# A change to a kernel

A Trainium2 kernel in raw Bass. Each change is traced through the code before it is run; then its result is given, and at the end why.

## The inputs

From the reference program:

~~~python
kernel_name = 'mk_adj_resnorm_d1_adj_r2_4d28b4'
_drawn_inputs = setup_inputs
def setup_inputs(seed: int=0):
    np.random.seed(seed)
    _w = jnp.asarray
    def _rec_inputs():
        import jax
        import jax.numpy as jnp
        _gk = jax.random.key(seed)
        x = -0.0002928 + 1 * jax.random.normal(jax.random.fold_in(_gk, 1), (8, 1024, 256), jnp.float32)
        _a = jax.random.bernoulli(jax.random.fold_in(_gk, 2), 0.0078125, (8, 1024, 1024))
        adj = _a
        return (x, adj)
    x, adj = _rec_inputs()
    def _L0_gnn_setup():
        import jax, jax.numpy as jnp
        import numpy as np
        QUERY_DIM = 256
        HEADS = 4
        DIM_HEAD = 64
        INNER = HEADS * DIM_HEAD
        B, N = (4, 1024)
        key = jax.random.key(seed)
        ks = jax.random.split(key, 6)
        s = 1.0 / np.sqrt(QUERY_DIM)
        x = jax.random.normal(ks[0], (B, N, QUERY_DIM), dtype=jnp.float32)
        adjacency_mask = jax.random.randint(ks[1], (B, N, N), 0, 2) > 0
        Wq = jax.random.normal(ks[2], (QUERY_DIM, INNER), dtype=jnp.float32) * s
        Wk = jax.random.normal(ks[3], (QUERY_DIM, INNER), dtype=jnp.float32) * s
        Wv = jax.random.normal(ks[4], (QUERY_DIM, INNER), dtype=jnp.float32) * s
        Wo = jax.random.normal(ks[5], (INNER, QUERY_DIM), dtype=jnp.float32) * (1.0 / np.sqrt(INNER))
        bo = jnp.zeros((QUERY_DIM,), dtype=jnp.float32)
        return {'x': x, 'adjacency_mask': adjacency_mask, 'Wq': Wq, 'Wk': Wk, 'Wv': Wv, 'Wo': Wo, 'bo': bo}
    _L0_gnn_all = _L0_gnn_setup()
    _L0_gnn_in = {k: v for k, v in _L0_gnn_all.items() if k in ('Wq', 'Wk', 'Wv', 'Wo', 'bo')}
    del _L0_gnn_all
    return {'x': x, 'adj': adj, 'L0_gnn_Wq': _L0_gnn_in['Wq'], 'L0_gnn_Wk': _L0_gnn_in['Wk'], 'L0_gnn_Wv': _L0_gnn_in['Wv'], 'L0_gnn_Wo': _L0_gnn_in['Wo'], 'L0_gnn_bo': _L0_gnn_in['bo']}
def setup_inputs(seed=0):
    import zlib
    import numpy as np
    out = dict(_drawn_inputs(seed))
    spreads = {'L0_gnn_bo': (0.0, 0.1)}
    factors = {}
    for name, (base, spread) in spreads.items():
        noise = np.random.default_rng([zlib.crc32(name.encode()), seed]).standard_normal(out[name].shape)
        drawn = base * np.exp(spread * noise) if base else spread * noise
        out[name] = jnp.asarray(drawn.astype(out[name].dtype))
    for name, factor in factors.items():
        out[name] = (out[name] * factor).astype(out[name].dtype)
    return out
~~~

## The kernel

This version passes the check below. Parts that the changes do not touch are left out, as marked.

~~~python
from contextlib import ExitStack
import concourse.bass as bass
from concourse import mybir
F32 = mybir.dt.float32
F32R = mybir.dt.float32r
BF16 = mybir.dt.bfloat16
U8 = mybir.dt.uint8
ALU = mybir.AluOpType
ACT = mybir.ActivationFunctionType
AX_X = mybir.AxisListType.X
P = 128
HALF = 512
COLUMNS = (slice(0, 64), slice(64, 128))
BIG = 2.0 ** 80
BATCHES = 8
EPS = 1e-5
def phase_order(pp, first=False, last=False):
    extra = {
        0: {0: [("prj", 0)], 1: [("prj", 1)], 2: [("v", 3), ("split", 0)], 3: [("prj", 2)], 4: [("prj", 3)], 5: [("o", 0)],
            6: [("o", 1), ("conv", 0)], 7: [("o", 2)]},
        1: {0: [("prj", 0), ("split", 1)], 1: [("o", 3), ("conv", 1)], 2: [("prj", 1)], 3: [("prj", 2), ("dev", 0), ("conv", 2)],
            4: [("prj", 3), ("dev", 1)], 5: [("v", 0), ("scale", 0)], 6: [("v", 1), ("scale", 2), ("scale", 4)],
            7: [("v", 2), ("scale", 6), ("conv", 3)]},
    }[pp]
    after = {0: {0: [("norm", 0)], 4: [("norm", 1)], 6: [("st", 0)]},
             1: {0: [("norm", 0)], 1: [("st", 1), ("st", 2)], 2: [("agg", 0)], 3: [("st", 3)], 4: [("norm", 1), ("agg", 1)]}}[pp]
# ... lines 27 to 29 left out
        after = {}
    if last and pp == 1:
        extra = {0: [("o", 3)], 2: [("dev", 0), ("dev", 1)], 4: [("scale", 0), ("scale", 2)], 5: [("scale", 4), ("scale", 6)]}
        after = {0: [("norm", 0)], 1: [("st", 1), ("st", 2)], 2: [("st", 3), ("agg", 0), ("agg", 1)], 4: [("norm", 1)]}
    blocks = []
    for n in range(8):
        order = [("mt", 0)] if first and n == 0 else []
        attention = [("att", n - 1)] if n else [("att_before", 7)]
        if last and pp == 1 and n == 7:
            order += [("s", (n, 0)), ("s", (n, 1))] + attention
        elif n % 4 == 3:
            order += [("max", (n, 0)), ("max", (n, 1))] + attention + [("s", (n, 0)), ("s", (n, 1)), ("mt", n // 4 + 1)]
        else:
            order += [("max", (n, 0)), ("s", (n, 0)), ("s", (n, 1)), ("max", (n, 1))] + attention
        order += after.get(n, [])
        if n % 4 == 1:
            order.append(("l", 0 if n > 4 else 1))
        order += extra.get(n, [])
        if n % 4 == 2:
            order.append(("newton", 0 if n > 4 else 1))
        blocks.append(order)
    return blocks
ORDERS = [phase_order(0), phase_order(1)]
FIRST_ORDER = phase_order(0, first=True)
LAST_ORDERS = [phase_order(0, last=True), phase_order(1, last=True)]
def blocks_of(b, pp):
    if b == pp == 0:
        return FIRST_ORDER
    return (LAST_ORDERS if b == BATCHES - 1 else ORDERS)[pp]
def steps_of(b, pp):
    return [step for block in blocks_of(b, pp) for step in block]
PROLOGUE = [("prj", 0), ("prj", 1), ("max", (4, 0)), ("keep", 0), ("keep", 1), ("conv", 1), ("max", (5, 0)), ("prj", 2), ("keep", 2), ("max", (6, 0)),
            ("max", (7, 0)), ("prj", 3), ("keep", 3), ("max", (4, 1)), ("max", (5, 1)), ("conv", 2), ("v", 0), ("max", (6, 1)),
            ("v", 1), ("max", (7, 1)), ("v", 2)]
FIRST_MAXIMA = [(n - 4, a) for kind, (n, a) in [step for step in PROLOGUE if step[0] == "max"]]
UNITS = ((0, 0), (1, 0), (1, 1), (0, 1))
BANKS_OF = {"s": 2, "max": 2, "prj": 1, "mt": 1, "v": 1, "o": 1, "l": 1}
class BankRing:
    def __init__(self, banks):
        self.banks, self.n, self.held = banks, 0, [None] * len(banks)
    def skip(self, kind):
        self.n += BANKS_OF.get(kind, 0)
    def take(self, kind, idx, b, pp):
        got = []
        for part in range(BANKS_OF[kind]):
            k = self.n % len(self.banks)
            got.append((self.banks[k], self.held[k]))
            self.held[k] = (kind, (*idx, part) if BANKS_OF[kind] == 2 else idx, b, pp)
            self.n += 1
        return got
def masked_attention_residual_norm(nc, xt, x, adj, adjt, wq, wk, wv, wo, bo, out):
    B, N, D = x.shape
    H = 4
    DH = D // H
    PAIRS = H // 2
    T = N // P
    KT = D // P
    SCALE = DH ** -0.5
    RING = 4
    WARM = 9
# ... lines 90 to 96 left out
    with ExitStack() as ctx:
        def sb(name, shape, dt=F32):
            return ctx.enter_context(nc.sbuf_tensor(name, shape, dt))
        def psum(name, shape):
            return ctx.enter_context(nc.psum_tensor(name, shape, F32))
        def sem(name):
            return ctx.enter_context(nc.semaphore(name))
# ... lines 104 to 116 left out
        x_parts = [sb(f"x_{part}", [P, KT, N], F32R) for part in ("hi", "lo")]
        w_parts = [[sb(f"w{n}_{part}", [P, KT, D], F32R) for part in ("hi", "lo")] for n in ("q", "k", "v")]
        adj_u8 = [sb(f"adj_u8_{i}", [P, 2, N], U8) for i in range(3)]
        mask_n = sb("mask_n", [P, T, N], BF16)
        mask_t = sb("mask_t", [P, T, N], U8)
        staged = [sb(f"staged{i}", [P, 4, N], F32R) for i in range(2)]
        hi = [[t[:, 0], t[:, 2]] for t in staged]
        lo = [[t[:, 1], t[:, 3]] for t in staged]
        plain = sb("plain", [P, 2, N])
        v_sb = sb("v_sb", [P, T, D])
        probs = [sb(f"probs{i}", [P, 2, 2, HALF]) for i in range(RING)]
        psums = sb("psums", [P, 2, 2, HALF])
        ot = sb("ot", [P, PAIRS, N])
        sums = sb("sums", [P, N])
        rsum = sb("rsum", [P, N])
        y = sb("y", [P, T, D])
        mx = sb("mx", [P, T, 2, 2])
        m = sb("m", [P, P])
        stats = sb("stats", [P, T, 6])
        mv = sb("mv", [P, T, 2])
        near = sb("near", [P, T])
        var = sb("var", [P, T])
        newton_t = sb("newton_t", [P, T])
        rstd = sb("rstd", [P, T])
        shift = sb("shift", [P, T])
        all_banks = [psum(f"ps{i}", [P, HALF]) for i in range(6)]
        ot_ps = psum("ot_ps", [P, 2, HALF])
        names = ("wq_in wk_in wv_in wo_in bias_in xt_first wq2_in wk2_in xt0_in xt1_in adj_in0 adj_in1 adj_in2 mask0_in mask1_in mask2_in mask3_in x0_in x1_in out0_st out1_st w_pool "
                 "ident_set const_set sel_set st_full pv_done max_full mt_full prj_full prj_out v_full l_full o_full "
                 "masked max_red m_done mrow_done lo_done n_done half_done l_copied r_near newton y_sum y_stat y_aggr "
                 "pair_done xh_done xl_done wh_done wl_done y_rstd y_tail tail_done y_done p_ready hi_done v_ready conv near_done sum_done xb_done")
        S = {n: sem(n) for n in names.split()}
        w_in = [S["wq_in"], S["wk_in"], S["wv_in"], S["wo_in"]]
        xt_in = [S["xt0_in"], S["xt1_in"]]
        adj_in = [S[f"adj_in{i}"] for i in range(3)]
        mask_in = [S[f"mask{c}_in"] for c in range(4)]
        x_in, out_st = [S["x0_in"], S["x1_in"]], [S["out0_st"], S["out1_st"]]
        def n_unit(s, n, a, h):
            return s * 32 + (4 * n + 2 * a + h + 1)
        def n_tile(s, n):
            return s * T + (n + 1)
        def n_max(s, i, a, h):
            if s == 0 and i < T // 2:
                return 2 * FIRST_MAXIMA.index((i, a)) + h + 1
            return s * 32 + (4 * i + 2 * a + h + 1)
        def n_half(s, f):
            return s * 2 + (f + 1)
        def n_sum(s, n):
            return s * 14 + (n // 4) * 7 + (n % 4) * 2 + 1
        def n_prj(s, k):
            return s * 4 + (k + 1)
        def n_four(b, c):
            return b * 4 + (c + 1)
        def max_of(s, n):
            return s + n // 4, (n + 4) % T
        def block_before(s, n):
            return (s, n - RING) if n >= RING else (s - 1, n - RING + T)
# ... lines 174 to 186 left out
            if kind == "l":
                return S["l_copied"], n_half(s - idx, idx)
            return S["y_sum"], n_four(b - 1, idx)
        def present(kind, idx, pp, first, last):
            if kind == "prj":
                return not last or pp == 0
            if kind == "mt":
                return not (last and pp == 1 and idx == 2)
            if kind == "max":
                return not (last and pp == 1 and idx[0] >= T // 2)
            if kind == "v":
                return not (last and pp == 1)
            if kind in ("att_before", "norm") or kind in ("l", "newton") and idx == 1:
                return not (first and pp == 0)
            if kind == "split":
                return not last
            if kind in ("o", "st", "agg", "dev", "scale"):
                return not first
            return True
        def drive(body):
            for b in range(B):
                body(b, b % 2, b == 0, b == B - 1)
        block = ctx.enter_context(nc.Block())
        @block.sync
        def _(sp):
            def load_adj(b, c):
                n = n_four(b, c) - 1
                if n >= 3:
                    sp.wait_ge(S["conv"], n - 2)
                sp.dma_start(adj_u8[n % 3][:], adj_v[b, c]).then_inc(adj_in[n % 3], 16)
            def load_mask(b, c):
                if b > 0:
                    sp.wait_ge(S["masked"], n_unit(b * 2 - 1, 4 + c, 1, 1))
                sp.dma_start(mask_t[:, 2 * c:2 * c + 2], adjt_v[b, c]).then_inc(mask_in[c], 16)
            def load_xt(b, f):
                if b == 1:
                    sp.wait_ge(S["prj_full"], n_prj(1, 2 * f + 1))
                    sp.wait_ge(S["v_full"], n_four(0, 2 * f + 1))
                elif b > 1:
                    sp.wait_ge(S["xl_done"], n_half(b - 2, f))
                fs = slice(f * HALF, (f + 1) * HALF)
                sp.dma_start(xt_sb[:, :, fs], xt_v[b][:, :, fs]).then_inc(xt_in[f], 16)
            def store(b, f):
                sp.wait_ge(S["y_done"], b * T + (T // 2) * (f + 1))
                h = slice(f * T // 2, (f + 1) * T // 2)
                sp.dma_start(out_v[b][:, h], y[:, h]).then_inc(out_st[f], 16)
            def load_x(b, f):
                if b > 0:
                    store(b - 1, f)
                    sp.wait_ge(out_st[f], b * 16)
                h = slice(f * T // 2, (f + 1) * T // 2)
                sp.dma_start(y[:, h], x_v[b][:, h]).then_inc(x_in[f], 16)
# ... lines 239 to 287 left out
        def _(pe):
            ring = BankRing(all_banks)
            def take(kind, idx, b, pp):
                banks = []
                for bank, before in ring.take(kind, idx, b, pp):
                    if before is not None:
                        pe.wait_ge(*bank_free(*before))
                    banks.append(bank)
                return banks
            def scores(s, n, a, banks):
# ... lines 298 to 301 left out
                for keys, queries in ((hi[r][1], hi[r][0]), (hi[r][1], lo[r][0]), (lo[r][1], hi[r][0])):
                    for h in range(2):
                        own = slice(h * DH, (h + 1) * DH)
                        nc.tensor.matmul(banks[h][:], keys[own, js], queries[own, fs], start=keys is hi[r][1] and queries is hi[r][0],
                                         stop=False)
                if n % 4 == 0 and a == 0:
                    pe.wait_ge(S["mrow_done"], n_half(s, f))
                for h in range(2):
                    own = slice(h * DH, (h + 1) * DH)
                    nc.tensor.matmul(banks[h][:], sel[own], mrow[own], start=False, stop=True).then_inc(S["st_full"], 1)
            def attend_tile(s, n, a):
                pp, j, f = s % 2, 2 * (n % 4) + a, n // 4
                if j == 0 and s > 0:
                    pe.wait_ge(S["n_done"], n_half(s - 1, f))
                if a == 0 and pp == 0 and f == 0:
                    pe.wait_ge(S["v_ready"], n_four(s // 2, n))
                pe.wait_ge(S["p_ready"], n_unit(s, n, a, 1))
                for h in range(2):
                    c = (pp * 2 + h) * DH
                    last = nc.tensor.matmul(ot_ps[h * DH:(h + 1) * DH, f], v_sb[:, j, c:c + DH], probs[n % RING][:, h, a],
                                            start=(j == 0), stop=(j == T - 1))
                return last
            def attend(s, n):
                attend_tile(s, n, 0)
                attend_tile(s, n, 1).then_inc(S["pv_done"], 1)
            def maxima(s, i, a, banks):
                r = s % 2
                if i == 0:
                    pe.wait_ge(S["hi_done"], n_prj(s, 1 + a))
                if i == T // 2:
                    pe.wait_ge(S["hi_done"], n_prj(s, 3))
                for h in range(2):
                    own = slice(h * DH, (h + 1) * DH)
                    nc.tensor.matmul(banks[h][:], hi[r][0][own, i * P:(i + 1) * P], hi[r][1][own, a * HALF:(a + 1) * HALF],
                                     start=True, stop=True).then_inc(S["max_full"], 1)
            def rows(s, f, bank):
                pe.wait_ge(S["m_done"], n_half(s, f) * 2)
                nc.tensor.matmul(bank[:, 0:P], m[:], ident[:], start=True, stop=True).then_inc(S["mt_full"], 1)
            def first_project(pp, k, bank, late=None):
                which, f = UNITS[k]
                for kt in range(KT):
                    if kt and late is not None:
                        pe.wait_ge(late, 16)
                    for half in COLUMNS:
                        last = nc.tensor.matmul(bank[half], w_sb[which][:, kt, pp * P + half.start:pp * P + half.stop],
                                                xt_sb[:, kt, f * HALF:(f + 1) * HALF], start=(kt == 0), stop=(kt == KT - 1))
                last.then_inc(S["prj_full"], 1)
            def project(b, pp, k, bank):
                which, f = UNITS[k]
# ... lines 351 to 354 left out
                for weights, tokens in ((wh, xh), (wl, xh), (wh, xl)):
                    if tokens is xl:
                        pe.wait_ge(S["xl_done"], n_half(b - 1, f))
                    for kt in range(KT):
                        last = nc.tensor.matmul(bank[:], weights[:, kt, pp * P:(pp + 1) * P], tokens[:, kt, f * HALF:(f + 1) * HALF],
                                                start=weights is wh and tokens is xh and kt == 0, stop=tokens is xl and kt == KT - 1)
                last.then_inc(S["prj_full"], 1)
            def values(c, bank):
                xh, xl = x_parts
                wh, wl = w_parts[2]
                terms = ((xh, wh), (xh, wl), (xl, wh))
                for t in range(2):
                    j = 2 * c + t
                    for n, (tokens, weights) in enumerate(terms):
                        for kt in range(KT):
                            last = nc.tensor.matmul(bank[:, t * D:(t + 1) * D], tokens[:, kt, j * P:(j + 1) * P], weights[:, kt, :],
                                                    start=(n == kt == 0), stop=(n == 2 and kt == KT - 1))
                last.then_inc(S["v_full"], 1)
            def first_values(c, bank):
                for t in range(2):
                    j = 2 * c + t
                    for kt in range(KT):
                        for half in COLUMNS:
                            last = nc.tensor.matmul(bank[half, t * D:(t + 1) * D], xt_sb[:, kt, j * P + half.start:j * P + half.stop],
                                                    w_sb[2][:, kt, :], start=(kt == 0), stop=(kt == KT - 1))
                last.then_inc(S["v_full"], 1)
            def row_sums(s, f, bank):
                pe.wait_ge(S["sum_done"], n_sum(s, 4 * f + 3))
                for h in range(2):
                    last = nc.tensor.matmul(bank[h * DH:(h + 1) * DH, :], ones[:], psums[:, h, f], start=True, stop=True)
                last.then_inc(S["l_full"], 1)
            def output(c, bank):
                for t in range(2):
                    i = 2 * c + t
                    for kt in range(KT):
                        for half in COLUMNS:
                            last = nc.tensor.matmul(bank[half, t * D:(t + 1) * D], ot[:, kt, i * P + half.start:i * P + half.stop],
                                                    w_sb[3][:, kt, :], start=(kt == 0), stop=(kt == KT - 1))
                last.then_inc(S["o_full"], 1)
            def body(b, par, first, last):
                for pp in range(2):
                    s = b * 2 + pp
                    for kind, idx in steps_of(b, pp):
# ... lines 398 to 406 left out
                        if kind == "o":
                            pe.wait_ge(S["n_done"], n_half(b * 2 - 1, idx // 2))
                        banks = take(kind, idx, b, pp)
                        if kind == "s":
# ... lines 411 to 444 left out
                elif kind == "v":
                    if idx == 0:
                        pe.wait_ge(S["wv_in"], 16)
                    first_values(idx, banks[0])
                else:
                    maxima(0, idx[0] - 4, idx[1], banks)
            pe.wait_ge(S["wo_in"], 16)
            pe.wait_ge(S["ident_set"], 1)
            pe.wait_ge(S["const_set"], 5)
            pe.wait_ge(S["sel_set"], 6)
            drive(body)
            end = 2 * B - 1
            pe.wait_ge(S["n_done"], n_half(end, 0))
            sums_at = [ot_ps[:, 0, 0:HALF // 2], take("l", 1, B, 0)[0][:, 0:HALF // 2]]
            def add_sums(part, start=False, stop=False):
                for c in range(2):
                    for h in range(2):
                        last = nc.tensor.matmul(sums_at[c][h * DH:(h + 1) * DH], ones[:], part[:, h, c * HALF // 2:(c + 1) * HALF // 2],
                                                start=start, stop=stop)
                    if stop:
                        last.then_inc(S["l_full"], 1)
            attend_tile(end, T - 1, 0)
            add_sums(probs[(T - 1) % RING][:, :, 0], start=True)
            pe.wait_ge(S["p_ready"], n_unit(end, T - 1, 1, 1))
            add_sums(probs[(T - 1) % RING][:, :, 1])
            bank, = take("o", 0, B, 0)
            output(0, bank)
            pe.wait_ge(S["sum_done"], n_sum(end, 5))
            add_sums(psums[:, :, 1])
            pe.wait_ge(S["pair_done"], 1)
            add_sums(psums[:, :, 0], stop=True)
            attend_tile(end, T - 1, 1).then_inc(S["pv_done"], 1)
            for c in range(1, 4):
                bank, = take("o", c, B, 0)
                if c > 1:
                    pe.wait_ge(S["half_done"], 2 * (c - 1))
                output(c, bank)
        @block.vector
        def _(dve):
            ring = BankRing(all_banks)
            def mask(s, n, a, banks):
                j, f = 2 * (n % 4) + a, n // 4
                if s % 2 == 0 and f == 0 and a == 0:
                    dve.wait_ge(mask_in[n], 16 * (s // 2 + 1))
                for h in range(2):
                    dve.wait_ge(S["st_full"], n_unit(s, n, a, h))
                    nc.vector.scalar_tensor_tensor(out=banks[h][:], in0=mask_t[:, j, f * HALF:(f + 1) * HALF], scalar=-1.0, in1=banks[h][:],
                                                   op0=ALU.add, op1=ALU.add).then_inc(S["masked"], 1)
            def sum_pair():
                both = probs[6 % RING]
                dve.wait_ge(S["l_full"], n_half(2 * B - 1, 0))
                nc.vector.tensor_tensor(out=psums[:, :, 0], in0=both[:, :, 0], in1=both[:, :, 1], op=ALU.add).then_inc(S["pair_done"], 1)
            def maxima(s, i, a, banks):
                if a == 0:
                    if i % 2 == 0:
                        dve.wait_ge(S["conv"], n_four(s // 2, i // 2))
                for h in range(2):
                    dve.wait_ge(S["max_full"], n_max(s, i, a, h))
                    nc.vector.tensor_tensor_reduce(
                        out=banks[h][:], in0=banks[h][:], in1=mask_n[:, i, a * HALF:(a + 1) * HALF], scale=1.0,
                        scalar=-3.0e38, op0=ALU.add, op1=ALU.max, accum_out=mx[:, i, h, a:a + 1]).then_inc(S["max_red"], 1)
                if i % 4 == 3 and a == 1:
                    f = i // 4
                    dve.wait_ge(S["max_red"], n_max(s, i, 1, 1))
                    if s + f > 0:
                        dve.wait_ge(S["mt_full"], n_half(s, f) - 1)
                    for at in (0, DH):
                        nc.vector.tensor_reduce(m[:, at:at + T], mx[:, 4 * f:4 * f + 4], AX_X, ALU.max).then_inc(S["m_done"], 1)
            def rows(s, f, bank):
                dve.wait_ge(S["mt_full"], n_half(s, f))
                rows = slice(0, DH + T)
                nc.vector.tensor_tensor(out=mrow[rows].rearrange("p (t q) -> p t q", q=P),
                                        in0=bank[rows, 0:P].rearrange("p (a q) -> p a q", a=1).to_broadcast([DH + T, T // 2, P]),
                                        in1=place[rows].to_broadcast([DH + T, T // 2, P]),
                                        op=ALU.mult).then_inc(S["mrow_done"], 1)
            def normalise(s, f):
                fs = slice(f * HALF, (f + 1) * HALF)
                dve.wait_ge(S["pv_done"], n_tile(s, 4 * f + 3))
                if s >= 2:
                    dve.wait_ge(S["o_full"], n_four(s // 2 - 1, 2 * f + 1))
                dve.wait_ge(S["newton"], n_half(s, f) * 3)
                nc.vector.tensor_tensor(out=ot[:, s % 2, fs], in0=ot_ps[:, f], in1=rsum[:, fs], op=ALU.mult).then_inc(S["n_done"], 1)
            def residual(b, c, bank):
                dve.wait_ge(S["xb_done"], b * 2 + c // 2 + 1)
                dve.wait_ge(S["o_full"], n_four(b, c))
                ys = y[:, 2 * c:2 * c + 2, :]
                nc.vector.tensor_tensor(out=ys, in0=bank[:].rearrange("p (t d) -> p t d", t=2), in1=ys,
                                        op=ALU.add).then_inc(S["y_sum"], 1)
            def statistics(b, c):
                dve.wait_ge(S["y_sum"], n_four(b, c))
                for t in range(2 * c, 2 * c + 2):
                    nc.vector.bn_stats(stats[:, t, :], y[:, t, :]).then_inc(S["y_stat"], 1)
            def aggregate(b, tiles):
                dve.wait_ge(S["y_stat"], b * T + tiles.stop)
                for t in range(T)[tiles]:
                    nc.vector.bn_aggr(mv[:, t, :], stats[:, t, :]).then_inc(S["y_aggr"], 1)
            def finish(tiles, count):
                def link(n):
                    dve.wait_ge(S["y_tail"], count * 4 + n)
                v, r, t = var[:, tiles], near[:, tiles], newton_t[:, tiles]
                nc.vector.tensor_scalar(v, mv[:, tiles, 1], EPS, None, ALU.add).then_inc(S["y_tail"], 1)
                dve.wait_ge(S["near_done"], 4 * B + 2 * count)
                nc.vector.tensor_tensor(out=t, in0=r, in1=r, op=ALU.mult).then_inc(S["y_tail"], 1)
                link(2)
                nc.vector.scalar_tensor_tensor(out=t, in0=t, scalar=-0.5, in1=v, op0=ALU.mult, op1=ALU.mult).then_inc(S["y_tail"], 1)
                link(3)
                nc.vector.scalar_tensor_tensor(out=rstd[:, tiles], in0=t, scalar=1.5, in1=r, op0=ALU.add, op1=ALU.mult).then_inc(S["y_tail"], 1)
                link(4)
            def scale(tiles):
                for t in range(T)[tiles]:
                    nc.vector.tensor_scalar(y[:, t, :], y[:, t, :], mv[:, t, 0:1], rstd[:, t:t + 1],
                                            ALU.subtract, ALU.mult).then_inc(S["tail_done"], 1)
            def body(b, par, first, last):
                for pp in range(2):
                    s = b * 2 + pp
                    for kind, idx in steps_of(b, pp):
# ... lines 561 to 579 left out
                        elif kind == "agg":
                            aggregate(b - 1, slice(idx * T // 2, (idx + 1) * T // 2))
            dve.wait_ge(S["ident_set"], 1)
            dve.wait_ge(S["const_set"], 5)
            by_head = [ident[:, 0:T].rearrange("p (t h) -> p t h", h=2), ident[:, DH:DH + T].rearrange("p (t h) -> p t h", h=2)]
            nc.vector.tensor_tensor(out=sel_t[:], in0=by_head[0][:, :, 0], in1=by_head[1][:, :, 1], op=ALU.add).then_inc(S["sel_set"], 1)
            nc.vector.tensor_tensor(out=place_t[:], in0=by_head[0], in1=by_head[1], op=ALU.add).then_inc(S["sel_set"], 1)
            dve.wait_ge(S["sel_set"], 2)
            nc.vector.tensor_reduce(sel_col[:], sel_t[:], AX_X, ALU.add).then_inc(S["sel_set"], 1)
            nc.vector.tensor_reduce(place[:], place_t[:], AX_X, ALU.add).then_inc(S["sel_set"], 1)
            dve.wait_ge(S["sel_set"], 4)
            nc.vector.tensor_copy(sel[:], sel_col[:].to_broadcast([P, P])).then_inc(S["sel_set"], 1)
            nc.vector.tensor_scalar(place[:], place[:], -1.0, None, ALU.mult).then_inc(S["sel_set"], 1)
            dve.wait_ge(S["sel_set"], 6)
            for kind, idx in PROLOGUE:
                if kind not in BANKS_OF:
                    continue
                banks = [bank for bank, _ in ring.take(kind, idx, -1, 1)]
                if kind == "max":
                    maxima(0, idx[0] - 4, idx[1], banks)
            drive(body)
            ring.take("l", 1, B, 0)
            out_banks = [ring.take("o", c, B, 0)[0][0] for c in range(4)]
            residual(B - 1, 0, out_banks[0])
            statistics(B - 1, 0)
            quarters = [slice(HALF, HALF + HALF // 2), slice(HALF + HALF // 2, N)]
            dve.wait_ge(S["l_full"], n_half(2 * B - 1, 1))
            nc.vector.reciprocal(rsum[:, quarters[0]], ot_ps[:, 0, 0:HALF // 2]).then_inc(S["half_done"], 1)
            dve.wait_ge(S["half_done"], 1)
            dve.wait_ge(S["pv_done"], n_tile(2 * B - 1, T - 1))
            dve.wait_ge(S["o_full"], n_four(B - 2, 3))
            nc.vector.tensor_tensor(out=ot[:, 1, quarters[0]], in0=ot_ps[:, 1, 0:HALF // 2], in1=rsum[:, quarters[0]],
                                    op=ALU.mult).then_inc(S["half_done"], 1)
            residual(B - 1, 1, out_banks[1])
            dve.wait_ge(S["newton"], 4 * B * 3)
            nc.vector.tensor_tensor(out=ot[:, 1, quarters[1]], in0=ot_ps[:, 1, HALF // 2:HALF], in1=rsum[:, quarters[1]],
                                    op=ALU.mult).then_inc(S["half_done"], 2)
            for c in range(1, 4):
                if c > 1:
                    residual(B - 1, c, out_banks[c])
                statistics(B - 1, c)
                aggregate(B - 1, slice(0, 4) if c == 1 else slice(2 * c, 2 * c + 2))
            for c in range(2):
                tiles = slice(T // 2 + 2 * c, T // 2 + 2 * c + 2)
                finish(tiles, c)
                scale(tiles)
        @block.scalar
        def _(act):
            ring = BankRing(all_banks)
            def convert(b, c):
                n = n_four(b, c) - 1
                act.wait_ge(adj_in[n % 3], 16 * (n // 3 + 1))
                if b > 0:
                    act.wait_ge(S["max_red"], n_max(b * 2 - 1, 2 * c + 1, 1, 1))
                nc.scalar.activation(mask_n[:, 2 * c:2 * c + 2, :], adj_u8[n % 3][:], ACT.Copy, bias=-1.0, scale=1.0).then_inc(S["conv"], 1)
            def exp(s, n, a, banks):
                if a == 0 and s * T + n >= RING:
                    before = block_before(s, n)
                    act.wait_ge(S["pv_done"], n_tile(*before))
                    act.wait_ge(S["sum_done"], n_sum(*before))
                for h in range(2):
                    act.wait_ge(S["masked"], n_unit(s, n, a, h))
                    nc.scalar.activation(probs[n % RING][:, h, a], banks[h][:], ACT.Exp, scale=SCALE * BIG).then_inc(S["p_ready"], 1)
            def split_tokens(b, f):
                fs = slice(f * HALF, (f + 1) * HALF)
                act.wait_ge(xt_in[f], 16 * b + 16)
                if b > 1:
                    act.wait_ge(S["prj_full"], n_prj(b * 2 - 1, 2 * f + 1))
                    act.wait_ge(S["v_full"], n_four(b - 1, 2 * f + 1))
                nc.scalar.copy(x_parts[0][:, :, fs], xt_sb[:, :, fs]).then_inc(S["xh_done"], 1)
            def split_weights():
                for n, late in enumerate(("wq2_in", "wk2_in", "wv_in")):
                    act.wait_ge(S[late], 16)
                    nc.scalar.copy(w_parts[n][0][:], w_sb[n][:]).then_inc(S["wh_done"], 1)
            def complement(count, queries):
                act.wait_ge(S["newton"], count * 3 - 2)
                nc.scalar.activation(sums[:, queries], sums[:, queries], ACT.Identity, bias=two[:, 0:1], scale=-1.0).then_inc(S["newton"], 1)
            def near_reciprocal(count, queries):
                nc.scalar.activation(rsum[:, queries], sums[:, queries], ACT.Ln).then_inc(S["r_near"], 1)
                act.wait_ge(S["r_near"], count * 2 - 1)
                nc.scalar.activation(rsum[:, queries], rsum[:, queries], ACT.Exp, scale=-1.0).then_inc(S["r_near"], 1)
            def high_part(s, k, bank):
                which, f = UNITS[k]
                act.wait_ge(S["prj_full"], n_prj(s, k))
                nc.scalar.activation(hi[s % 2][which][:, f * HALF:(f + 1) * HALF], bank[:], ACT.Copy,
                                     scale=1.0 if which else 1.0 / BIG).then_inc(S["hi_done"], 1)
            def rounded_part(s, k):
                which, f = UNITS[k]
                fs = slice(f * HALF, (f + 1) * HALF)
                act.wait_ge(S["prj_out"], n_prj(s, k))
                nc.scalar.copy(hi[s % 2][which][:, fs], plain[:, which, fs]).then_inc(S["hi_done"], 1)
            def whole_part(s, k, bank):
                which, f = UNITS[k]
                act.wait_ge(S["prj_full"], n_prj(s, k))
                if s > 0:
                    act.wait_ge(S["lo_done"], n_prj(s - 1, k))
                nc.scalar.activation(plain[:, which, f * HALF:(f + 1) * HALF], bank[:], ACT.Copy,
                                     scale=1.0 if which else 1.0 / BIG).then_inc(S["prj_out"], 1)
            def values(b, c, bank):
                act.wait_ge(S["v_full"], n_four(b, c))
                if b > 0:
                    act.wait_ge(S["pv_done"], n_tile(b * 2 - 1, 4 + c))
                nc.scalar.copy(v_sb[:, 2 * c:2 * c + 2, :], bank[:].rearrange("p (t d) -> p t d", t=2)).then_inc(S["v_ready"], 1)
            def row_sums(s, f, bank):
                fs = slice(f * HALF, (f + 1) * HALF)
                act.wait_ge(S["l_full"], n_half(s, f))
                if s > 0:
                    act.wait_ge(S["n_done"], n_half(s - 1, f))
                nc.scalar.copy(sums[:, fs], bank[:]).then_inc(S["l_copied"], 1)
                act.wait_ge(S["l_copied"], n_half(s, f))
                near_reciprocal(n_half(s, f), fs)
            def deviation(b, tiles, count):
                act.wait_ge(S["y_aggr"], b * T + tiles.stop)
                nc.scalar.activation(near[:, tiles], mv[:, tiles, 1], ACT.Ln, bias=eps[:, 0:1], scale=1.0).then_inc(S["near_done"], 1)
                act.wait_ge(S["near_done"], count * 2 - 1)
                nc.scalar.activation(near[:, tiles], near[:, tiles], ACT.Exp, scale=-0.5).then_inc(S["near_done"], 1)
            def scale(b, tiles):
                if tiles.start % 4 == 0:
                    act.wait_ge(S["y_rstd"], n_half(b, tiles.start // 4) * 7)
                for t in range(T)[tiles]:
                    nc.scalar.activation(y[:, t, :], y[:, t, :], ACT.Identity, bias=shift[:, t:t + 1],
                                         scale=rstd[:, t:t + 1]).then_inc(S["y_done"], 1)
            def body(b, par, first, last):
                for pp in range(2):
                    s = b * 2 + pp
                    for kind, idx in steps_of(b, pp):
# ... lines 706 to 712 left out
                            ring.skip(kind)
                            continue
                        banks = [bank for bank, _ in ring.take(kind, idx, b, pp)] if kind in BANKS_OF else []
                        if kind == "split_w":
                            split_weights()
                        elif kind == "split":
                            split_tokens(b + 1, idx)
                        elif kind == "newton":
                            f = idx
                            complement(n_half(s - f, f), slice(f * HALF, (f + 1) * HALF))
                        elif kind == "s":
                            exp(s, *idx, banks)
                        elif kind == "prj":
                            whole_part(s + 1, idx, banks[0])
                            rounded_part(s + 1, idx)
                        elif kind == "v":
                            values(b + pp, idx, banks[0])
                        elif kind == "l":
                            row_sums(s - idx, idx, banks[0])
                        elif kind == "dev":
                            deviation(b - 1, slice(idx * T // 2, (idx + 1) * T // 2), n_half(b - 1, idx))
                        elif kind == "scale":
                            scale(b - 1, slice(idx, idx + 2))
            for n in range(2):
                act.dma_start(w_sb[n][:, :, 0:P], w_v[n][:, :, 0:P]).then_inc(w_in[n], 16)
            nc.scalar.preload_act_table_set("natural_log_exp_and_others")
            act.wait_ge(S["const_set"], 5)
            kept = {}
            convert(0, 0)
# ... lines 742 to 744 left out
                    continue
                if kind == "keep":
                    whole_part(0, idx, kept[idx])
                    continue
                banks = [bank for bank, _ in ring.take(kind, idx, -1, 1)]
                if kind == "prj":
                    kept[idx] = banks[0]
                    high_part(0, idx, banks[0])
                elif kind == "v":
                    values(0, idx, banks[0])
            drive(body)
            quarter = slice(HALF + HALF // 2, N)
            (bank, _), = ring.take("l", 1, B, 0)
            act.wait_ge(S["l_full"], n_half(2 * B - 1, 1) + 1)
            nc.scalar.copy(sums[:, quarter], bank[:, 0:HALF // 2]).then_inc(S["l_copied"], 1)
            act.wait_ge(S["l_copied"], n_half(2 * B - 1, 1))
            near_reciprocal(n_half(2 * B - 1, 1), quarter)
            complement(4 * B, quarter)
            deviation(B - 1, slice(0, 4), 2 * B - 1)
            deviation(B - 1, slice(4, 6), 2 * B)
            scale(B - 1, slice(0, 2))
            deviation(B - 1, slice(6, 8), 2 * B + 1)
            scale(B - 1, slice(2, 4))
        @block.gpsimd
        def _(pool):
            nc.gpsimd.memset(psums[:, 0, 0, 0:P], 1.0).then_inc(S["w_pool"], 1)
            pool.wait_ge(S["w_pool"], 1)
            nc.gpsimd.affine_select(out=ident[:], in_=psums[:, 0, 0, 0:P], compare_op=ALU.is_equal, fill=0.0, base=0,
                                    pattern=[[-1, P]], channel_multiplier=1).then_inc(S["ident_set"], 1)
            nc.gpsimd.memset(eps[:], EPS).then_inc(S["const_set"], 1)
            nc.gpsimd.memset(m[:], 0.0).then_inc(S["const_set"], 1)
            nc.gpsimd.memset(two[:], 2.0).then_inc(S["const_set"], 1)
            nc.gpsimd.memset(ones[:], 1.0).then_inc(S["const_set"], 1)
            nc.gpsimd.memset(mrow[:].bitcast(F32), 0.0).then_inc(S["const_set"], 1)
            def ratio(count, queries):
                l, r = sums[:, queries], rsum[:, queries]
                pool.wait_ge(S["r_near"], count * 2)
                nc.gpsimd.tensor_tensor(out=l, in0=l, in1=r, op=ALU.mult).then_inc(S["newton"], 1)
            def exact(count, queries):
                l, r = sums[:, queries], rsum[:, queries]
                pool.wait_ge(S["newton"], count * 3 - 1)
                nc.gpsimd.tensor_tensor(out=r, in0=r, in1=l, op=ALU.mult).then_inc(S["newton"], 1)
            def low_tokens(b, f):
                fs = slice(f * HALF, (f + 1) * HALF)
                pool.wait_ge(S["xh_done"], n_half(b - 1, f))
                nc.gpsimd.tensor_tensor(out=x_parts[1][:, :, fs], in0=xt_sb[:, :, fs], in1=x_parts[0][:, :, fs].bitcast(F32),
                                        op=ALU.subtract).then_inc(S["xl_done"], 1)
            def low_weights():
                for n in range(3):
                    pool.wait_ge(S["wh_done"], n + 1)
                    nc.gpsimd.tensor_tensor(out=w_parts[n][1][:], in0=w_sb[n][:], in1=w_parts[n][0][:].bitcast(F32),
                                            op=ALU.subtract).then_inc(S["wl_done"], 1)
            def low_part(s, k):
                (which, f) = UNITS[k]
                fs = slice(f * HALF, (f + 1) * HALF)
                pool.wait_ge(S["hi_done"], n_prj(s, k))
                pool.wait_ge(S["prj_out"], n_prj(s, k))
                nc.gpsimd.tensor_tensor(out=lo[s % 2][which][:, fs], in0=plain[:, which, fs], in1=hi[s % 2][which][:, fs].bitcast(F32),
                                        op=ALU.subtract).then_inc(S["lo_done"], 1)
            def sum_tile(s, n, a):
                f, both = n // 4, probs[n % RING]
                pool.wait_ge(S["p_ready"], n_unit(s, n, a, 1))
                if n % 4 == 0:
                    if a == 0:
                        return
                    if s > 0:
                        pool.wait_ge(S["l_full"], n_half(s - 1, f))
                    nc.gpsimd.tensor_tensor(out=psums[:, :, f], in0=both[:, :, 0], in1=both[:, :, 1], op=ALU.add).then_inc(S["sum_done"], 1)
                    return
                pool.wait_ge(S["sum_done"], n_sum(s, n - 1) + a)
                nc.gpsimd.tensor_tensor(out=psums[:, :, f], in0=psums[:, :, f], in1=both[:, :, a], op=ALU.add).then_inc(S["sum_done"], 1)
            def add_bias(b, f):
                h = slice(f * T // 2, (f + 1) * T // 2)
                pool.wait_ge([S["x0_in"], S["x1_in"]][f], b * 16 + 16)
                nc.gpsimd.tensor_tensor(out=y[:, h], in0=y[:, h], in1=bias_row[:].rearrange("p (a d) -> p a d", a=1).to_broadcast([P, T // 2, D]),
                                        op=ALU.add).then_inc(S["xb_done"], 1)
            def deviation(b, f):
                h, count = slice(f * T // 2, (f + 1) * T // 2), n_half(b, f)
                def link(n):
                    pool.wait_ge(S["y_rstd"], (count - 1) * 7 + n)
# ... lines 825 to 880 left out
_OUT = ((8, 1024, 256), "float32")
def kernel(x, adj, L0_gnn_Wq, L0_gnn_Wk, L0_gnn_Wv, L0_gnn_Wo, L0_gnn_bo):
# ... lines 883 to 893 left out
    for name, a in sent.items():
        a = _np.ascontiguousarray(a)
        arrays[f"in_{name}_dram"] = a
        args.append(nc.dram_tensor(f"in_{name}_dram", a.shape, _mybir.dt.from_np(a.dtype), kind="ExternalInput").ap())
    args.append(nc.dram_tensor("out_0_dram", _OUT[0], _mybir.dt.from_np(_np.dtype(_OUT[1])), kind="ExternalOutput").ap())
# ... lines 899 to 902 left out
~~~

## The check

Each version is built for the chip and then run in the instruction-level simulator with its race detector on. The run must end, and the outputs must be finite and agree with the reference within bounds. A version can fail by a data race, a semaphore race, a deadlock, NaN or inf, wrong values, a read of memory that it has not written, or a refusal by the build. The simulator fills memory that was never written with NaN and refuses most reads of bytes that still belong to an earlier tile. The race detector takes semaphore waits and drains, with what follows from them, as order. Queue order serves between TensorE's matmuls and transposes, except in the row-tile case below; on another engine it does not order a compute instruction's write after an earlier compute instruction's read, whatever the distance. It also counts as data races, when nothing orders them, two engines on one PSUM bank and 32-partition quadrant, reads included; two matmuls from different row tiles of one tiling mode into one bank and quadrant; and two Pool instructions in which different Q7 cores both read or both write the same 16 partitions, the cores being counted from each operand's start partition. A wait on an engine's compute instruction covers its earlier compute instructions. Most reads of SBUF or PSUM bytes last written under another tensor's name are refused, padding included.

## Change 1, to the kernel above

~~~diff
--- before.py
+++ after.py
@@ -41,6 +41,8 @@
             order += [("max", (n, 0)), ("max", (n, 1))] + attention + [("s", (n, 0)), ("s", (n, 1)), ("mt", n // 4 + 1)]
         else:
             order += [("max", (n, 0)), ("s", (n, 0)), ("s", (n, 1)), ("max", (n, 1))] + attention
+        if n % 4 == 0:
+            order.append(("raw", 0 if n else 1))
         order += after.get(n, [])
         if n % 4 == 1:
             order.append(("l", 0 if n > 4 else 1))
@@ -126,6 +128,7 @@
         v_sb = sb("v_sb", [P, T, D])
         probs = [sb(f"probs{i}", [P, 2, 2, HALF]) for i in range(RING)]
         psums = sb("psums", [P, 2, 2, HALF])
+        raw = sb("raw", [P, 2, HALF])
         ot = sb("ot", [P, PAIRS, N])
         sums = sb("sums", [P, N])
         rsum = sb("rsum", [P, N])
@@ -139,10 +142,10 @@
         newton_t = sb("newton_t", [P, T])
         rstd = sb("rstd", [P, T])
         shift = sb("shift", [P, T])
-        all_banks = [psum(f"ps{i}", [P, HALF]) for i in range(6)]
-        ot_ps = psum("ot_ps", [P, 2, HALF])
+        all_banks = [psum(f"ps{i}", [P, HALF]) for i in range(7)]
+        ot_ps = psum("ot_ps", [P, HALF])
         names = ("wq_in wk_in wv_in wo_in bias_in xt_first wq2_in wk2_in xt0_in xt1_in adj_in0 adj_in1 adj_in2 mask0_in mask1_in mask2_in mask3_in x0_in x1_in out0_st out1_st w_pool "
-                 "ident_set const_set sel_set st_full pv_done max_full mt_full prj_full prj_out v_full l_full o_full "
+                 "ident_set const_set sel_set st_full pv_done ot_out max_full mt_full prj_full prj_out v_full l_full o_full "
                  "masked max_red m_done mrow_done lo_done n_done half_done l_copied r_near newton y_sum y_stat y_aggr "
                  "pair_done xh_done xl_done wh_done wl_done y_rstd y_tail tail_done y_done p_ready hi_done v_ready conv near_done sum_done xb_done")
         S = {n: sem(n) for n in names.split()}
@@ -196,7 +199,7 @@
                 return not (last and pp == 1 and idx[0] >= T // 2)
             if kind == "v":
                 return not (last and pp == 1)
-            if kind in ("att_before", "norm") or kind in ("l", "newton") and idx == 1:
+            if kind in ("att_before", "norm") or kind in ("l", "newton", "raw") and idx == 1:
                 return not (first and pp == 0)
             if kind == "split":
                 return not last
@@ -311,14 +314,14 @@
                     nc.tensor.matmul(banks[h][:], sel[own], mrow[own], start=False, stop=True).then_inc(S["st_full"], 1)
             def attend_tile(s, n, a):
                 pp, j, f = s % 2, 2 * (n % 4) + a, n // 4
-                if j == 0 and s > 0:
-                    pe.wait_ge(S["n_done"], n_half(s - 1, f))
+                if j == 0 and s + f > 0:
+                    pe.wait_ge(S["ot_out"], n_half(s, f) - 1)
                 if a == 0 and pp == 0 and f == 0:
                     pe.wait_ge(S["v_ready"], n_four(s // 2, n))
                 pe.wait_ge(S["p_ready"], n_unit(s, n, a, 1))
                 for h in range(2):
                     c = (pp * 2 + h) * DH
-                    last = nc.tensor.matmul(ot_ps[h * DH:(h + 1) * DH, f], v_sb[:, j, c:c + DH], probs[n % RING][:, h, a],
+                    last = nc.tensor.matmul(ot_ps[h * DH:(h + 1) * DH], v_sb[:, j, c:c + DH], probs[n % RING][:, h, a],
                                             start=(j == 0), stop=(j == T - 1))
                 return last
             def attend(s, n):
@@ -454,8 +457,7 @@
             pe.wait_ge(S["sel_set"], 6)
             drive(body)
             end = 2 * B - 1
-            pe.wait_ge(S["n_done"], n_half(end, 0))
-            sums_at = [ot_ps[:, 0, 0:HALF // 2], take("l", 1, B, 0)[0][:, 0:HALF // 2]]
+            sums_at = [take("l", 1, B, 0)[0][:, 0:HALF // 2] for _ in range(2)]
             def add_sums(part, start=False, stop=False):
                 for c in range(2):
                     for h in range(2):
@@ -468,6 +470,7 @@
             pe.wait_ge(S["p_ready"], n_unit(end, T - 1, 1, 1))
             add_sums(probs[(T - 1) % RING][:, :, 1])
             bank, = take("o", 0, B, 0)
+            pe.wait_ge(S["n_done"], n_half(end, 0))
             output(0, bank)
             pe.wait_ge(S["sum_done"], n_sum(end, 5))
             add_sums(psums[:, :, 1])
@@ -519,11 +522,11 @@
                                         op=ALU.mult).then_inc(S["mrow_done"], 1)
             def normalise(s, f):
                 fs = slice(f * HALF, (f + 1) * HALF)
-                dve.wait_ge(S["pv_done"], n_tile(s, 4 * f + 3))
+                dve.wait_ge(S["ot_out"], n_half(s, f))
                 if s >= 2:
                     dve.wait_ge(S["o_full"], n_four(s // 2 - 1, 2 * f + 1))
                 dve.wait_ge(S["newton"], n_half(s, f) * 3)
-                nc.vector.tensor_tensor(out=ot[:, s % 2, fs], in0=ot_ps[:, f], in1=rsum[:, fs], op=ALU.mult).then_inc(S["n_done"], 1)
+                nc.vector.tensor_tensor(out=ot[:, s % 2, fs], in0=raw[:, f], in1=rsum[:, fs], op=ALU.mult).then_inc(S["n_done"], 1)
             def residual(b, c, bank):
                 dve.wait_ge(S["xb_done"], b * 2 + c // 2 + 1)
                 dve.wait_ge(S["o_full"], n_four(b, c))
@@ -598,21 +601,21 @@
                 if kind == "max":
                     maxima(0, idx[0] - 4, idx[1], banks)
             drive(body)
-            ring.take("l", 1, B, 0)
+            sums_at = [ring.take("l", 1, B, 0)[0][0] for _ in range(2)]
             out_banks = [ring.take("o", c, B, 0)[0][0] for c in range(4)]
             residual(B - 1, 0, out_banks[0])
             statistics(B - 1, 0)
             quarters = [slice(HALF, HALF + HALF // 2), slice(HALF + HALF // 2, N)]
             dve.wait_ge(S["l_full"], n_half(2 * B - 1, 1))
-            nc.vector.reciprocal(rsum[:, quarters[0]], ot_ps[:, 0, 0:HALF // 2]).then_inc(S["half_done"], 1)
+            nc.vector.reciprocal(rsum[:, quarters[0]], sums_at[0][:, 0:HALF // 2]).then_inc(S["half_done"], 1)
             dve.wait_ge(S["half_done"], 1)
             dve.wait_ge(S["pv_done"], n_tile(2 * B - 1, T - 1))
             dve.wait_ge(S["o_full"], n_four(B - 2, 3))
-            nc.vector.tensor_tensor(out=ot[:, 1, quarters[0]], in0=ot_ps[:, 1, 0:HALF // 2], in1=rsum[:, quarters[0]],
+            nc.vector.tensor_tensor(out=ot[:, 1, quarters[0]], in0=ot_ps[:, 0:HALF // 2], in1=rsum[:, quarters[0]],
                                     op=ALU.mult).then_inc(S["half_done"], 1)
             residual(B - 1, 1, out_banks[1])
             dve.wait_ge(S["newton"], 4 * B * 3)
-            nc.vector.tensor_tensor(out=ot[:, 1, quarters[1]], in0=ot_ps[:, 1, HALF // 2:HALF], in1=rsum[:, quarters[1]],
+            nc.vector.tensor_tensor(out=ot[:, 1, quarters[1]], in0=ot_ps[:, HALF // 2:HALF], in1=rsum[:, quarters[1]],
                                     op=ALU.mult).then_inc(S["half_done"], 2)
             for c in range(1, 4):
                 if c > 1:
@@ -680,6 +683,11 @@
                 if b > 0:
                     act.wait_ge(S["pv_done"], n_tile(b * 2 - 1, 4 + c))
                 nc.scalar.copy(v_sb[:, 2 * c:2 * c + 2, :], bank[:].rearrange("p (t d) -> p t d", t=2)).then_inc(S["v_ready"], 1)
+            def attention(s, f):
+                act.wait_ge(S["pv_done"], n_tile(s, 4 * f + 3))
+                if s > 0:
+                    act.wait_ge(S["n_done"], n_half(s - 1, f))
+                nc.scalar.copy(raw[:, f], ot_ps[:]).then_inc(S["ot_out"], 1)
             def row_sums(s, f, bank):
                 fs = slice(f * HALF, (f + 1) * HALF)
                 act.wait_ge(S["l_full"], n_half(s, f))
@@ -722,6 +730,8 @@
                             complement(n_half(s - f, f), slice(f * HALF, (f + 1) * HALF))
                         elif kind == "s":
                             exp(s, *idx, banks)
+                        elif kind == "raw":
+                            attention(s - idx, idx)
                         elif kind == "prj":
                             whole_part(s + 1, idx, banks[0])
                             rounded_part(s + 1, idx)
@@ -754,6 +764,7 @@
                     values(0, idx, banks[0])
             drive(body)
             quarter = slice(HALF + HALF // 2, N)
+            ring.take("l", 1, B, 0)
             (bank, _), = ring.take("l", 1, B, 0)
             act.wait_ge(S["l_full"], n_half(2 * B - 1, 1) + 1)
             nc.scalar.copy(sums[:, quarter], bank[:, 0:HALF // 2]).then_inc(S["l_copied"], 1)
~~~

### Trace

1. Hunks in order:
- `phase_order`: `("raw", 1)` in block 0 and `("raw", 0)` in block 4, after the attention step.
- SBUF: `raw` [P, 2, 512] F32.
- PSUM: `all_banks` 6 to 7; `ot_ps` from two banks to one; semaphore `ot_out`.
- `present`: raw 1 is absent in the first phase.
- PE `attend_tile`: wait on `ot_out` instead of `n_done`, and one bank as output.
- PE tail: two `take("l", ...)` banks; the `n_done` wait moves down to just before `output(0, bank)`.
- DVE `normalise`: waits `ot_out`, reads `raw`.
- DVE tail: two "l" takes, reciprocal from `sums_at[0]`, `ot_ps` without a half index.
- ACT: new `attention`, its dispatch, one more tail take.

2. Space. PSUM is 7 + 1 = 8 banks of 2 KiB, the 16 KiB of a partition; before it was 6 + 2. `raw` adds 4096 B. Printed SBUF tensors come to about 175,000 B. The unseen ones (`xt_sb`, `w_sb`, `bias_row`, `mrow`, constants) have shapes implied by use, near 21,000 B. That gives about 200,000 against about 212,800, though lines 104 to 116 are left out.

3. Do the `ot_out` counts match? `attention(s - idx, idx)` runs as (0,0), (0,1), (1,0)... and gives 1, 2, 3, so (s,f) gives `n_half(s, f)` = 2s+f+1. PE at j = 0 waits for `n_half(s, f) - 1`:
- s=0,f=0: no wait, and nothing has used the bank.
- s=0,f=1: 1, the copy of (0,0).
- s=1,f=0: 2, the copy of (0,1).
- s=15,f=1: 31, the copy of (15,0).
Each is exactly the copy of the preceding half, so the single bank is never restarted (`start=(j == 0)`) before it is saved.

4. Does `attention` read a finished bank? It waits `pv_done` for `n_tile(s, 4 * f + 3)`. For (15,0) that is 124, put on tile 3's second attend. PE cannot write tile 4 until `ot_out` 31, so ACT and PE never meet in the bank's quadrants. Both 64-partition head halves are written before the increment; the Trainium skill's PSUM page says matmuls complete in program order.

5. Can ACT hang in `attention`? Block 4 on ACT: exp(4,0), exp(4,1), raw 0. On PE: max, s, s, max, att 3, needing `p_ready` of tile 3, already issued by ACT. Block 0: PE runs att_before 7 on probabilities of the previous phase. The takes before it are M0a M0b S0a S0b S1a S1b M1a M1b; with seven banks M1b follows M0a, freed by DVE without raw, and M1a follows a step of the prior block. exp(0) needs `pv_done` of tile 4 of the previous phase, earlier still. No cycle.

6. Is `raw[:, f]` overwritten early? ACT waits `n_done` for `n_half(s-1, f)`. `("norm", 0)` stands in block 0 and `("norm", 1)` in block 4, for the previous phase, as their absence in the first phase fits; the DVE dispatch is left out. For attention(15,0), count 29 comes from normalise(14,0) in block 0. For attention(14,1), count 28 comes from normalise(13,1) in block 4 of phase 14. Both precede on DVE, whose inputs (`newton`, `o_full`) come from earlier blocks. `normalise` itself waits `ot_out` `n_half(s, f)`, so `raw` is written under its own name before the first read. Its operands are SBUF F32 starting at partition 0, legal on DVE.

7. What hung on the old PE wait for `n_done`?
- `sums` and `rsum` in `row_sums`: ACT still waits `n_done` itself.
- `ot`: PE step "o" waits `n_done`, DVE waits `o_full`.
- `v_sb`: `values` waits `pv_done`.
- `probs`: `exp` waits `pv_done` and `sum_done`.
- `psums`: Pool waits `l_full`.
DVE's removed `pv_done` wait is implied by `ot_out`, since ACT posted that after waiting on `pv_done`.

8. The tail is sharper: DVE's reciprocal overwrites `rsum[:, quarters[0]]`, read earlier by normalise(14,1) on DVE, and queue order does not cover a write after a read. DVE waits `l_full` 32. PE posts that in `add_sums(psums[:, :, 0], stop=True)`, which follows the relocated `n_done` wait for 31. Count 31 covers normalise(14,1), count 30. ACT's tail copy into `sums[:, quarter]` and its Ln into `rsum` wait `l_full` 33, behind the same wait. The moved line therefore still stands ahead of what needs it.

9. Tail banks. All three engines take l, l, then o 0 to 3 (ACT stops after l, l). Six takes on seven banks do not wrap, so no output lands on a sum bank. PE's c=0 is the first bank, which DVE reciprocates; c=1 is the second, which ACT copies after its discarded take. ACT and DVE thus read different banks. The older holders are the last score and preceding steps, freed by work that does not wait on later PE instructions; `bank_free` is partly left out. `output(0)` reads `ot` half 0 after `n_done` 31, and the add_sums before it do not touch `ot`.

10. Tail use of `ot_ps`: attend tiles (15, 4..7) are f=1 and fill the one bank. No `raw` step follows in that phase, and DVE reads `ot_ps[:, 0:256]` and `[:, 256:512]` after `pv_done` 128. PE writes it no more. The values equal those of the old `ot_ps[:, 1]`.

11. Ring of seven elsewhere. PE, DVE and ACT each build it from `all_banks` and advance by `BANKS_OF`; "raw" is absent there, so `skip` adds 0. PE's filter for bankless kinds is in the omitted lines 398 to 406, and it already handles "norm", "agg", "conv". In the prologue prj 0 takes bank 0 and the next user is max (6,0), positions 7 and 8, after "keep" 0 and 1. Its free condition is taken from the held tuple, not from the bank number.

12. `present`: `and` binds before `or`, so raw 1 is absent only when first and pp == 0; raw 0 always runs. For b=0, pp=1, raw 1 gives attention(0,1), skipping the `n_done` wait, with nothing earlier in `raw[:, 1]`.

13. Weighing: no fault appears in counts, banks or order. The riskiest new access is the single `ot_ps` bank being restarted by the next half, closed by `pe.wait_ge(S["ot_out"], n_half(s, f) - 1)`; the `rsum` overwrite in the tail is closed by the moved `n_done` wait before the stopping sums. What remains uncertain is only in omitted lines. The forecast is a pass.

Verdict before the run: it passes the check (chance of passing: 90 in 100).

### Result

The version passed the check. It also gave the right result on a Trainium2 chip.

## Why change 1 passed

A near version failed with a data race:

~~~text
RaceCondition: Single-core race (core 0)
READ(ot) without proper synchronization with prior op WRITE(ot) which is DVE instruction #1809, but this READ is only synchronized with DVE instructions through #1808.
Prior Instruction I-9103 : DVE TensorTensor wait:S[newton]>=93 out=[dt.float32@ot_set+1024:[[2048, 128], [1, 512]]] in=[dt.float32@raw_set:[[1024, 128], [1, 512]], dt.float32@rsum_set:[[1024, 128], [1, 512]]] op=AluOpType.mult  update:S[n_done]++1
[cut]
~~~

From that version to this one:

~~~diff
--- before.py
+++ after.py
@@ -471,4 +471,5 @@
             add_sums(probs[(T - 1) % RING][:, :, 1])
             bank, = take("o", 0, B, 0)
+            pe.wait_ge(S["n_done"], n_half(end, 0))
             output(0, bank)
             pe.wait_ge(S["sum_done"], n_sum(end, 5))
~~~

The place most easily broken is the tail's first output product. Before the change, `pe.wait_ge(S["n_done"], n_half(end, 0))` stood ahead of the tail because `sums_at` reused `ot_ps`. The sums now have ring banks, but `output(0, bank)` still reads `ot` for the first tokens, both pairs. The line is kept, moved to just before that call.

`end` is 15, so it waits for 2·15 + 0 + 1 = 31, the increment of `normalise(15, 0)`. The waits on `ot_out` cannot replace it: 31 there means only that ScalarE copied `ot_ps` into `raw`, before VectorE multiplies.

The near version lacks exactly this line. Its message names a VectorE TensorTensor with `S[newton]>=93`, which is 31·3. It writes `ot_set+1024`, 512 elements (`ot[:, 1, 0:512]`), from `raw` and `rsum`: this is `normalise(15, 0)`. The READ(ot), likely a matmul of `output(0, bank)`, was ordered only through DVE instruction #1808, one short of #1809.

The rule comes from the check and the message: a cross-engine read needs a wait that covers the write. The single `ot_ps` bank is safe through `pe.wait_ge(S["ot_out"], n_half(s, f) - 1)`, whose increment follows ScalarE's read.

The trace in hindsight. The forecast was right. Step 9 decided the case: "`output(0)` reads `ot` half 0 after `n_done` 31". Steps 3 and 4 close the reuse of the single `ot_ps` bank; recounting gives 31 for (15,1) and `pv_done` 124 for (15,0). Step 8's counts 30, 31, 32 and 33 also hold.



Step 13 credits the moved wait only with the `rsum` overwrite, while the near run reported `ot`. Step 5's bank release, step 6's place for the norm steps, step 9's older holders and step 2's unseen tensors rested on left-out lines. The pass settles these for this build and simulator run, the fit in space included; the chip run separately gave the right result.

To carry over. When a result is staged through a new buffer and a consumer wait moves to the copy's semaphore, list every later reader of the final product. Check that each still waits on the final writer, above all in a tail where one early wait served several uses.
